# A change to a kernel

A Trainium2 kernel in raw Bass. Each change is traced through the code before it is run; then its result is given, and at the end why.

## The inputs

From the reference program:

~~~python
kernel_name = 'mk_vit_tower_d1_tok_img1024_r4_ebd50e'
~~~

The reference program's inputs, by name, type and shape:

~~~text
x: float32 [64, 3, 256, 256]
L0_tok_scharr: float32 [2, 1, 3, 3]
L0_attn_w: float32 [256]
L0_attn_u: float32 [256]
L0_attn_time_mix_k: float32 [1, 1, 256]
L0_attn_time_mix_v: float32 [1, 1, 256]
L0_attn_time_mix_r: float32 [1, 1, 256]
L0_attn_Wk: float32 [256, 256]
L0_attn_Wv: float32 [256, 256]
L0_attn_Wr: float32 [256, 256]
L0_attn_Wo: float32 [256, 256]
L0_ffn_Wg: float32 [8, 256]
L0_ffn_ln_scale: float32 [8, 256]
L0_ffn_ln_bias: float32 [8, 256]
L0_ffn_W1: float32 [8, 256, 64]
L0_ffn_b1: float32 [8, 64]
L0_ffn_W2: float32 [8, 64, 256]
L0_ffn_b2: float32 [8, 256]
~~~

## The kernel

This version passes the check below. Parts that the changes do not touch are left out, as marked.

~~~python
import concourse.bass as bass
from concourse import mybir
from contextlib import ExitStack
F32 = mybir.dt.float32
F32R = mybir.dt.float32r
BF16 = mybir.dt.bfloat16
ALU = mybir.AluOpType
ACT = mybir.ActivationFunctionType
AXIS_X = mybir.AxisListType.X
GRAY_WEIGHTS = (0.2989, 0.587, 0.114)
LN_EPS = 1e-5
NEVER = -1e38
BONUS_CAP = 40.0
MASK_OUT = -float(2 ** 40)
GRAY, EDGE, WKV, PROJ, FFN = range(5)
RESULTS_AHEAD = 2
UNROLL = 4
class Step:
    def __init__(self, j, u, pairs):
        self.j, self.u, self.pairs = j, u, pairs
    def first(self):
        return isinstance(self.j, int) and UNROLL * self.j + self.u == 0
    def has(self, stage):
        return not isinstance(self.j, int) or 0 <= UNROLL * self.j + self.u - stage < self.pairs
    def buf(self, stage, n=2):
        return (self.u - stage) % n
    def count(self, stage, per_pair, k, back=0):
        v = self.j * (UNROLL * per_pair) + (per_pair * (self.u - stage - back) + k)
        return min(max(0, v), per_pair * self.pairs) if isinstance(v, int) else v
    def dma_count(self, stage, dmas, n=2, back=0):
        v = self.j * (UNROLL // n * 16 * dmas) + 16 * dmas * ((self.u - stage - back) // n + 1)
        return max(0, v) if isinstance(v, int) else v
    def results(self, k, back=0):
        return RESULTS_AHEAD + self.count(FFN, 2, k, back)
def vision_layer(nc, x, scharr, w, u, time_mix_k, time_mix_v, time_mix_r, Wk, Wv, Wr, Wo,
                 Wg, ln_scale, ln_bias, W1, b1, W2, b2, out):
    B, NCOL, T, D = x.shape
    E, _, H = W1.shape
    P = 128
    PAIRS = B // 2
    HALF = T // P
    CH = D // P
    NB = HALF * 2
    NM = E * H // P
    assert T == 256 and D == 256 and NCOL == 3 and E == 8 and E * H == 512
    assert PAIRS % UNROLL == 0 and PAIRS // UNROLL >= 2
    ROW_W, ROW_U, ROW_TM = 0, 2, (4, 6, 8)
    ROW_SCALE, ROW_BIAS, ROW_B1 = 10, 10 + E * CH, 10 + 2 * E * CH
    ROWS = ROW_B1 + NM
    x_planes = x.rearrange("n c h w -> (n c) h w")
    gray_halo_dram = nc.dram_tensor("gray_halo_dram", [2, P, D + 2], F32).ap()
    with ExitStack() as ctx:
        def sb(name, shape, dt=F32):
            return ctx.enter_context(nc.sbuf_tensor(name, shape, dt))
        def sem(name):
            return ctx.enter_context(nc.semaphore(name))
# ... lines 57 to 68 left out
        gate = sb("gate", [P, NB, T])
# ... lines 70 to 77 left out
        rwkv_hi, rwkv_lo = [sb(f"rwkv_{part}", [P, NB, T], F32R) for part in ("hi", "lo")]
# ... lines 79 to 96 left out
        ident = sb("ident", [P, P])
# ... lines 98 to 101 left out
        params = sb("params", [P, ROWS])
        w_hi, w_lo = [[sb(f"w_{n}_{p}", [P, CH, D], F32R) for n in "kvro"] for p in ("hi", "lo")]
        wg_parts = sb("wg_parts", [P, CH, 2 * E], F32R)
        w1_hi, w1_lo = [sb(f"w1_{n}", [P, CH, E * H], F32R) for n in ("hi", "lo")]
        b1_full = sb("b1_full", [P, NM])
# ... lines 107 to 118 left out
        scharr_lo = sb("scharr_lo", [P, 6], F32R)
        w_raw = [(gate, bonus)[i // 2][:, 2 * (i % 2):2 * (i % 2) + 2, :] for i in range(4)]
        wg_raw = edge[3][0:E, 0, :]
        params_raw = edge[3][0:ROWS, 1, 0:P]
        b2_raw = edge[3][:, 2, :]
        b2_rest = edge[3][:, 3, :]
        b2_mid = den_state[:, 0, 0:128].bitcast(BF16)
        w1_raw = hidden[:, 0:2, :, :].rearrange("p a b c -> p a (b c)")
        halo_planes = v_sb[:, 0:3, :]
        halo_gray = v_sb[:, 3, :]
        halo_hi, halo_lo = [t[:, 0, :, :].rearrange("p i t -> p (i t)")[:, 0:D + 2]
                            for t in (normed2_hi, normed2_lo)]
        w1_scaled = resid[0][:, :, :].rearrange("p (a b) d -> p a (b d)", a=CH)
        shift = normed2[:, 0:3, 0:P]
        band = normed[:, 0:3, :].rearrange("p a (b m) -> p (a b) m", b=2)
        bank = [ctx.enter_context(nc.psum_tensor(f"bank{i}", [P, 512], F32)) for i in range(8)]
        logits_parts = bank[7][:, 0:NB * 2 * E].rearrange("p (b e) -> p b e", b=NB)
        route_ps = bank[2][:, 0:256].bitcast(BF16)
        BANK_EDGE, BANK_WO, BANK_K, BANK_V, BANK_R = (0, 1, 2, 3), (4, 5), (6, 7), (0, 1), (7, 0)
        BANK_W = (5, 6, 4, 7)
        BANK_HIDDEN, BANK_NORMED2, BANK_Y, BANK_NORMED = (3, 4, 5, 6), (1, 2), (3, 4), (5, 6)
        params_ps, wg_ps, b1_ps = bank[0][:, 0:ROWS], bank[1][:, 0:CH * E], bank[2][:, 0:NM * E]
        planes_in = [sem(f"planes_in{i}") for i in range(2)]
        s_params_in, s_scharr_in, s_scharr_dj_in = sem("params_in"), sem("scharr_in"), sem("scharr_dj_in")
        s_w_in, s_wg_in, s_w1_in, s_w2_in = sem("w_in"), sem("wg_in"), sem("w1_in"), sem("w2_in")
        s_b2_in, s_halo_planes_in = sem("b2_in"), sem("halo_planes_in")
        s_cleared, s_built = sem("cleared"), sem("built")
        s_dve_setup, s_act_setup, s_pe_setup = sem("dve_setup"), sem("act_setup"), sem("pe_setup")
        halo_in = sem("halo_in")
        stored = [sem(f"stored{i}") for i in range(4)]
        s_red, s_red_green, s_gray, s_gray_hi, s_gray_lo = [sem(n) for n in (
            "red", "red_green", "gray_done", "gray_hi_done", "gray_lo_done")]
        s_edge_ps, s_abs, s_edge = sem("edge_ps"), sem("abs"), sem("edge_done")
        s_stats, s_moments, s_log_var, s_rstd = [[sem(f"{n}{i}") for i in range(2)] for n in (
            "stats", "moments", "log_var", "rstd")]
        s_normed, s_normed_ps, s_normed_t = sem("normed"), sem("normed_ps"), sem("normed_t")
        s_diff, s_mixed, s_proj_ps = sem("diff"), sem("mixed"), sem("proj_ps")
        s_mixed_hi, s_mixed_lo = sem("mixed_hi_done"), sem("mixed_lo_done")
        s_rwkv_hi, s_rwkv_lo = sem("rwkv_hi_done"), sem("rwkv_lo_done")
        s_v, s_gate = sem("v"), sem("gate")
        s_max, s_gap, s_fresh_arg, s_decay_arg, s_cap_arg, s_exps = [sem(n) for n in (
            "max_done", "gap_done", "fresh_arg", "decay_arg", "cap_arg", "exps")]
        s_den_state, s_den, s_fresh_v, s_num_state = [sem(n) for n in (
            "den_state_done", "den_done", "fresh_v_done", "num_state_done")]
        s_log_den, s_recip, s_bonus_v, s_num, s_gated, s_rwkv = [sem(n) for n in (
            "log_den", "recip", "bonus_v", "num", "gated", "rwkv_done")]
        s_wo_ps, s_resid = sem("wo_ps"), sem("resid_done")
        s_normed2, s_normed2_ps, s_normed2_hi, s_normed2_lo = [sem(n) for n in (
            "normed2_done", "normed2_ps", "normed2_hi_done", "normed2_lo_done")]
        s_shift = sem("shift")
        s_normed_i = (s_normed, s_normed2)
        s_logits_sum = sem("logits_sum")
        s_logits, s_best, s_hits, s_ranked, s_best_rank, s_route, s_route_ps, s_route_t = [sem(n) for n in (
            "logits", "best_done", "hits", "ranked", "best_rank_done", "route", "route_ps", "route_t")]
        s_hidden_ps, s_hidden, s_y_ps, s_result = [sem(n) for n in (
            "hidden_ps", "hidden_done", "y_ps", "result_done")]
        def run_steps(eng, step, setup_before={}):
            for i in range(UNROLL):
                if i in setup_before:
                    setup_before[i]()
                step(Step(0, i, PAIRS))
            if UNROLL in setup_before:
                setup_before[UNROLL]()
            with eng.Fori(1, PAIRS // UNROLL) as j:
                for i in range(UNROLL):
                    step(Step(j, i, PAIRS))
            for i in range(UNROLL):
                step(Step(PAIRS // UNROLL, i, PAIRS))
        block = ctx.enter_context(nc.Block())
        @block.sync
        def _(sp):
            def load_planes(j, c, buf):
                for half in range(HALF):
                    first = j * (UNROLL * 6) + 6 * c
                    src = x_planes[bass.ds(first, 6), half * P:(half + 1) * P, :]
                    sp.dma_start(planes[buf][:, 2 * half:2 * half + 2, :, :].rearrange("p i c w -> p (i c) w"),
                                 src.rearrange("n p w -> p n w")).then_inc(planes_in[buf], 16)
            for i in range(3):
                sp.dma_start(halo_planes[:, i, :], x[:, i, P - 1:P + 1, :].rearrange("n r w -> n r w")
                             ).then_inc(s_halo_planes_in, 16)
            sp.dma_start(scharr_all[:, :], scharr.rearrange("o i h w -> (o i h w)")
                         .partition_broadcast(P)).then_inc(s_scharr_in, 16)
            for i in range(3):
                sp.dma_start(scharr_dj[32 * i:32 * i + 3, :], scharr.rearrange("o i h w -> w (o i h)"),
                             allow_slow_non_contiguous=True).then_inc(s_scharr_dj_in, 16)
            rows = [(ROW_W, w.rearrange("(r c) -> r c", c=P)), (ROW_U, u.rearrange("(r c) -> r c", c=P))]
            rows += [(r, t.rearrange("a b (r c) -> (a b r) c", c=P))
                     for r, t in zip(ROW_TM, (time_mix_k, time_mix_v, time_mix_r))]
            rows += [(ROW_SCALE, ln_scale.rearrange("e (r c) -> (e r) c", c=P)),
                     (ROW_BIAS, ln_bias.rearrange("e (r c) -> (e r) c", c=P)),
                     (ROW_B1, b1.rearrange("e h -> (e h)").rearrange("(r c) -> r c", c=P))]
            sp.wait_ge(s_cleared, 1)
            for r, src in rows:
                sp.dma_start(params_raw[r:r + src.shape[0], :], src).then_inc(s_params_in, 16)
            load_planes(0, 0, 0)
            sp.dma_start(wg_raw, Wg).then_inc(s_wg_in, 16)
            for ct in range(CH):
                sp.dma_start(w1_raw[:, ct, :].rearrange("p (e h) -> p e h", e=E),
                             W1[:, ct * P:(ct + 1) * P, :].rearrange("e p h -> p e h")).then_inc(s_w1_in, 16)
            for src, dst in zip((Wk, Wv, Wr, Wo), w_raw):
                sp.dma_start(dst, src.rearrange("(a p) c -> p a c", p=P)).then_inc(s_w_in, 16)
            for i in range(3):
                sp.dma_start(b2_raw[32 * i:32 * i + E, :], b2).then_inc(s_b2_in, 16)
            sp.dma_start(w2_sb[:, :, :], W2.rearrange("e h d -> (e h) d").rearrange("(m p) d -> p m d", p=P)
                         ).then_inc(s_w2_in, 16)
            sp.wait_ge(s_cleared, 2)
            sp.wait_ge(s_dve_setup, 4)
            for i in range(4):
                part, rows = i // 2, slice(64 * (i % 2), 64 * (i % 2) + 64)
                sp.dma_start(gray_halo_dram[part, rows, :], (halo_hi, halo_lo)[part][rows, :].bitcast(F32)
                             ).then_inc(stored[i], 16)
            for i in range(4):
                sp.wait_ge(stored[i], 16)
            sp.wait_ge(s_built, 1)
            def step(at):
                if at.has(GRAY):
                    b = at.buf(GRAY)
                    sp.wait_ge(s_gray, at.count(GRAY, 1, 1, back=2))
                    if not at.first():
                        load_planes(at.j, at.u, b)
                    sp.wait_ge(s_edge_ps, at.count(GRAY, 4, 4, back=1))
                    for i, part in enumerate((0, 0, 1)):
                        row = at.j * (UNROLL * 4) + 4 * at.u
                        src = bass.AP(gray_halo_dram.tensor, part * P * (D + 2) + row * (D + 2),
                                      [[1, 3], [D + 2, 4], [1, D]])
                        dst = halo[32 * i:32 * i + 3, :, :, :].bitcast(F32).rearrange("p i r w -> p (i r) w")
                        sp.dma_start(dst, src).then_inc(halo_in, 16)
                if at.has(FFN):
                    b = at.buf(FFN, 4)
                    for half in range(HALF):
                        sp.wait_ge(s_result, at.results(half + 1))
                        first = at.j * (UNROLL * 2) + 2 * (at.u - FFN)
                        dst = out[bass.ds(first, 2), half * P:(half + 1) * P, :].rearrange("n p w -> p n w")
                        sp.dma_start(dst, edge[b][:, 2 * half:2 * half + 2, :]).then_inc(stored[b], 16)
            run_steps(sp, step)
            for i in range(4):
                sp.wait_ge(stored[i], 16 + 16 * HALF * PAIRS // 4)
        @block.gpsimd
        def _(pool):
            pool.memset(b2_raw, 0.0).then_inc(s_cleared, 1)
            for t in (halo_hi, halo_lo):
                pool.memset(t[:, 0:1].bitcast(F32), 0.0)
                pool.memset(t[:, D + 1:D + 2].bitcast(F32), 0.0)
            pool.memset(shift, 0.0).then_inc(s_cleared, 1)
            pool.wait_ge(s_cleared, 2)
            for di in range(3):
                pool.affine_select(out=shift[:, di, :], in_=shift[:, di, :], compare_op=ALU.not_equal, fill=1.0,
                                   base=1 - di, pattern=[[-1, P]], channel_multiplier=1).then_inc(s_cleared, 1)
            pool.memset(mask_rows[:, :], MASK_OUT).then_inc(s_cleared, 1)
            pool.wait_ge(s_cleared, 6)
            pool.affine_select(out=mask_rows[:, :], in_=mask_rows[:, :], compare_op=ALU.is_ge, fill=0.0,
                               base=96 * H, pattern=[[1, E * H]], channel_multiplier=-H).then_inc(s_cleared, 1)
            pool.wait_ge(s_cleared, 7)
            pool.affine_select(out=mask_rows[:, :], in_=mask_rows[:, :], compare_op=ALU.is_ge, fill=0.0,
                               base=H - 1 - 96 * H, pattern=[[-1, E * H]], channel_multiplier=H).then_inc(s_cleared, 1)
            pool.memset(halo[:, :, :, :].bitcast(F32), 0.0)
            for g in (gray_hi, gray_lo):
                pool.memset(g[:, :, 0:1].bitcast(F32), 0.0)
                pool.memset(g[:, :, D + 1:D + 2].bitcast(F32), 0.0)
            pool.memset(normed_t[:, :, 0:1], 0.0)
            pool.memset(max_state[:, :, 0:1], NEVER)
            for t in (fresh, decay):
                pool.memset(t[:, :, 0:1], 0.0)
            for e in range(E):
                pool.memset(descending[:, e:e + 1], float(E - e))
            pool.memset(cap[:, :], BONUS_CAP)
            pool.memset(eps[:, 0:1], LN_EPS)
            pool.memset(eps[:, 1:2], LN_EPS * LN_EPS)
            pool.memset(band_halo[:, :, :].bitcast(F32), 0.0)
            pool.memset(b2_parts[:, :], 0.0)
            pool.memset(route[:, :, :], 0.0).then_inc(s_built, 1)
        @block.vector
        def _(dve):
            own = [0]
            def done(ins):
                own[0] += 1
                ins.then_inc(s_dve_setup, 1)
                dve.wait_ge(s_dve_setup, own[0])
            dve.wait_ge(s_halo_planes_in, 48)
            done(dve.tensor_scalar(halo_gray, halo_planes[:, 0, :], GRAY_WEIGHTS[0], None, ALU.mult))
# ... lines 299 to 315 left out
            for i in range(3):
                rows = slice(32 * i, 32 * i + 3)
                dve.tensor_tensor(scharr_lo[rows, :], scharr_dj[rows, :], scharr_hi[rows, :].bitcast(F32),
                                  ALU.subtract)
            for di in range(3):
                for c in range(2):
                    for dj in range(3):
                        weight = scharr_all[:, 9 * c + 3 * di + dj:9 * c + 3 * di + dj + 1]
                        b = band[:, 3 * c + dj, :]
                        if di == 0:
                            ins = dve.tensor_scalar(b, shift[:, di, :], weight, None, ALU.mult)
                        else:
                            ins = dve.scalar_tensor_tensor(out=b, in0=shift[:, di, :], scalar=weight, in1=b,
                                                           op0=ALU.mult, op1=ALU.add)
                done(ins)
            done(dve.tensor_copy(band_hi[:, :, :], band))
            done(dve.tensor_tensor(band_lo[:, :, :], band, band_hi[:, :, :].bitcast(F32), ALU.subtract))
            dve.wait_ge(s_built, 1)
            for half, (col, di) in enumerate(((P - 1, 2), (0, 0))):
                for c in range(2):
                    for i, part in enumerate((scharr_hi, scharr_lo, scharr_hi)):
                        rows = slice(32 * i, 32 * i + 3)
                        ins = dve.tensor_copy(band_halo[rows, 2 * half + c, col:col + 1],
                                              part[rows, 3 * c + di:3 * c + di + 1].bitcast(F32))
            done(ins)
            dve.wait_ge(s_pe_setup, 1)
            done(dve.tensor_copy(params[:, :], params_ps))
            dve.wait_ge(s_pe_setup, 2)
            wg_t = wg_ps.rearrange("p (c e) -> p c e", c=CH)
            done(dve.tensor_copy(wg_parts[:, :, 0:E], wg_t))
            dve.tensor_tensor(wg_parts[:, :, E:2 * E], wg_t, wg_parts[:, :, 0:E].bitcast(F32), ALU.subtract)
            dve.wait_ge(s_pe_setup, 3)
            for m in range(NM):
                for i in range(2):
                    rows = slice(64 * i, 64 * i + 64)
                    col = m * E + 2 * m + i
                    ins = dve.tensor_tensor(b1_full[rows, m:m + 1], b1_ps[rows, col:col + 1],
                                            params[rows, ROW_B1 + m:ROW_B1 + m + 1], ALU.add)
            done(ins)
            assert own[0] == SETUP_CONV
            def setup_projections():
                dve.tensor_copy(best[:, 0:1], cap[:, :]).then_inc(s_result, RESULTS_AHEAD)
                dve.tensor_scalar(cap_less_u[:, :], params[:, ROW_U:ROW_U + CH], -1.0, BONUS_CAP,
                                  ALU.mult, ALU.add)
                dve.wait_ge(s_act_setup, 2)
                done(dve.tensor_scalar(neg_exp_w[:, :], exp_w[:, :], -1.0, None, ALU.mult))
                dve.wait_ge(s_pe_setup, 4)
                for i in range(4):
                    hi, lo = [t[i][:, :, :].rearrange("p a d -> p (a d)") for t in (w_hi, w_lo)]
                    scale = 0.5 if i == 3 else 1.0
                    done(dve.tensor_scalar(hi, bank[BANK_W[i]][:, :], scale, None, ALU.mult))
                    ins = dve.scalar_tensor_tensor(out=lo, in0=bank[BANK_W[i]][:, :], scalar=scale,
                                                   in1=hi.bitcast(F32), op0=ALU.mult, op1=ALU.subtract)
                done(ins)
                assert own[0] == SETUP_PROJECTIONS
            def setup_experts():
                for ct in range(CH):
                    cols = params[:, ROW_SCALE + ct:ROW_BIAS:CH]
                    done(dve.tensor_tensor(w1_scaled[:, ct, :].rearrange("p (e h) -> p e h", e=E),
                                           w1_raw[:, ct, :].rearrange("p (e h) -> p e h", e=E),
                                           cols.unsqueeze(2).to_broadcast([P, E, H]), ALU.mult))
                done(dve.tensor_copy(w1_hi[:, :, :], w1_scaled))
                done(dve.tensor_tensor(w1_lo[:, :, :], w1_scaled, w1_hi[:, :, :].bitcast(F32), ALU.subtract))
                dve.wait_ge(s_b2_in, 48)
                b2_high = b2_parts[:, :]
                done(dve.tensor_copy(b2_mid, b2_raw))
                done(dve.tensor_tensor(b2_rest, b2_raw, b2_mid, ALU.subtract))
                done(dve.tensor_copy(b2_high[0:E, :], b2_mid[0:E, :]))
                done(dve.tensor_copy(b2_mid, b2_rest))
                done(dve.tensor_copy(b2_high[32:32 + E, :], b2_mid[32:32 + E, :]))
                done(dve.tensor_tensor(b2_rest, b2_rest, b2_mid, ALU.subtract))
                done(dve.tensor_copy(b2_high[64:64 + E, :], b2_rest[64:64 + E, :]))
                assert own[0] == SETUP_ALL
            def layer_norm_moments(i, src):
                for b in range(NB):
                    ins = dve.bn_stats(stats[i][:, b, :], src[:, b, :])
                ins.then_inc(s_stats[i], 1)
            def aggregate(i):
                for b in range(NB):
                    ins = dve.bn_aggr(moments[i][:, b, :], stats[i][:, b, :])
                ins.then_inc(s_moments[i], 1)
            def residual(half, at):
                dve.wait_ge(s_wo_ps, at.count(PROJ, 2, half + 1))
                dve.tensor_tensor(resid[at.buf(PROJ)][:, 2 * half:2 * half + 2, :], pair_view(bank[BANK_WO[half]]),
                                  edge[at.buf(PROJ, 4)][:, 2 * half:2 * half + 2, :], ALU.add
                                  ).then_inc(s_resid, 1)
            def edge_sum(half, at):
                dve.wait_ge(s_abs, at.count(EDGE, 4, 2 * half + 2))
                hh = edge[at.buf(EDGE, 4)][:, 2 * half:2 * half + 2, :].rearrange("p i w -> p (i w)")
                dve.tensor_tensor(hh, hh, abs_a[:, half, :], ALU.add).then_inc(s_edge, 1)
            def step(at):
                if at.has(FFN):
                    dve.wait_ge(s_logits, at.count(FFN, 1, 1))
                    dve.tensor_reduce(logits[:, :, :], logits_parts.rearrange("p b (n e) -> p b e n", n=2),
                                      AXIS_X, ALU.add).then_inc(s_logits_sum, 1)
                if at.has(EDGE):
                    edge_sum(0, at)
# ... lines 413 to 417 left out
                if at.has(WKV):
# ... lines 419 to 427 left out
                    for ct in range(CH):
                        dve.wait_ge(s_max, at.count(WKV, 2, 1 + ct))
                        dve.tensor_tensor(gap[:, 2 * ct:2 * ct + 2, :], pair_view(bank[BANK_K[ct]]),
                                          max_state[:, 2 * ct:2 * ct + 2, 0:T], ALU.subtract).then_inc(s_gap, 1)
                if at.has(EDGE):
                    dve.wait_ge(s_edge, at.count(EDGE, 2, 2))
# ... lines 434 to 465 left out
                if at.has(GRAY):
                    b = at.buf(GRAY)
                    dve.wait_ge(s_red, at.count(GRAY, 1, 1))
                    dve.scalar_tensor_tensor(out=gray[:, :, :], in0=planes[b][:, :, 1, :], scalar=GRAY_WEIGHTS[1],
                                             in1=gray[:, :, :], op0=ALU.mult, op1=ALU.add).then_inc(s_red_green, 1)
                if at.has(EDGE):
                    aggregate(0)
# ... lines 473 to 476 left out
                if at.has(EDGE):
                    dve.wait_ge(s_normed, at.count(EDGE, 1, 1, back=1))
                    dve.wait_ge(s_rstd[0], at.count(EDGE, 1, 1))
                    dve.scalar_tensor_tensor(out=neg_shift[:, :], in0=moments[0][:, :, 0], scalar=-1.0,
                                             in1=rstd[0][:, :], op0=ALU.mult, op1=ALU.mult).then_inc(s_shift, 1)
                if at.has(PROJ):
                    dve.wait_ge(s_rstd[1], at.count(PROJ, 1, 1))
# ... lines 484 to 488 left out
                if at.has(GRAY):
                    dve.wait_ge(s_red_green, at.count(GRAY, 1, 1))
                    dve.scalar_tensor_tensor(out=gray[:, :, :], in0=planes[at.buf(GRAY)][:, :, 2, :],
                                             scalar=GRAY_WEIGHTS[2], in1=gray[:, :, :],
                                             op0=ALU.mult, op1=ALU.add).then_inc(s_gray, 1)
                if at.has(WKV):
                    dve.wait_ge(s_exps, at.count(WKV, 3, 2))
                    dve.tensor_tensor_scan(flat(den_state), flat(decay), flat(fresh), 0.0,
                                           ALU.mult, ALU.add).then_inc(s_den_state, 1)
                    dve.wait_ge(s_v, at.count(WKV, 2, 2))
                    dve.wait_ge(s_den_state, at.count(WKV, 1, 1))
                    dve.tensor_tensor(fresh[:, :, 1:T + 1], fresh[:, :, 1:T + 1], v_sb[:, :, :],
                                      ALU.mult).then_inc(s_fresh_v, 1)
                    dve.wait_ge(s_exps, at.count(WKV, 3, 3))
                    dve.tensor_tensor(den[:, :, :], bonus[:, :, :], den_state[:, :, 0:T],
                                      ALU.add).then_inc(s_den, 1)
                    dve.tensor_tensor(bonus[:, :, :], bonus[:, :, :], v_sb[:, :, :], ALU.mult
                                      ).then_inc(s_bonus_v, 1)
                    dve.wait_ge(s_fresh_v, at.count(WKV, 1, 1))
                    dve.tensor_tensor_scan(flat(num_state), flat(decay), flat(fresh), 0.0,
                                           ALU.mult, ALU.add).then_inc(s_num_state, 1)
                    dve.wait_ge(s_num_state, at.count(WKV, 1, 1))
                    dve.wait_ge(s_bonus_v, at.count(WKV, 1, 1))
# ... lines 512 to 520 left out
                if at.has(WKV):
                    dve.wait_ge(s_num, at.count(WKV, 1, 1))
                    dve.wait_ge(s_gate, at.count(WKV, 2, 2))
                    dve.scalar_tensor_tensor(out=bonus[:, :, :], in0=gate[:, :, :], scalar=1.0, in1=bonus[:, :, :],
                                             op0=ALU.add, op1=ALU.mult).then_inc(s_gated, 1)
                if at.has(GRAY):
                    dve.wait_ge(s_gray_hi, at.count(GRAY, 1, 1))
                    dve.tensor_tensor(gray_lo[:, :, 1:D + 1], gray[:, :, :], gray_hi[:, :, 1:D + 1].bitcast(F32),
                                      ALU.subtract).then_inc(s_gray_lo, 1)
                if at.has(FFN):
                    dve.wait_ge(s_resid, at.count(FFN, 2, 2))
                    for half in range(HALF):
                        dve.wait_ge(s_y_ps, at.count(FFN, 2, half + 1))
                        dve.tensor_tensor(edge[at.buf(FFN, 4)][:, 2 * half:2 * half + 2, :],
                                          pair_view(bank[BANK_Y[half]]), resid[at.buf(FFN)][:, 2 * half:2 * half + 2, :],
                                          ALU.add).then_inc(s_result, 1)
                if at.has(WKV):
                    dve.wait_ge(s_gated, at.count(WKV, 1, 1))
                    dve.wait_ge(s_recip, at.count(WKV, 1, 1))
                    dve.tensor_tensor(rwkv, bonus[:, :, :], den[:, :, :], ALU.mult).then_inc(s_rwkv, 1)
                if at.has(EDGE):
                    dve.wait_ge(s_normed_t, at.count(EDGE, 2, 2))
                    dve.tensor_tensor(step_diff[:, :, :], normed_t[:, :, 1:T + 1], normed_t[:, :, 0:T],
                                      ALU.subtract).then_inc(s_diff, 1)
                if at.has(WKV):
                    dve.wait_ge(s_rwkv_hi, at.count(WKV, 1, 1))
# ... lines 547 to 557 left out
            def mix(i, at):
                for ct in range(CH):
                    seg = slice(2 * ct, 2 * ct + 2)
                    ins = dve.scalar_tensor_tensor(
                        out=mixed[i][:, seg, :], in0=step_diff[:, seg, :],
                        scalar=params[:, ROW_TM[i] + ct:ROW_TM[i] + ct + 1],
                        in1=normed_t[:, seg, 0:T], op0=ALU.mult, op1=ALU.add)
                ins.then_inc(s_mixed, 1)
            def mixed_rest(i, stage, at):
                dve.wait_ge(s_mixed_hi, at.count(stage, 3, i + 1))
                dve.wait_ge(s_proj_ps, at.count(stage, 6, 2 * i + 2, back=1))
                dve.tensor_tensor(mixed_lo[i][:, :, :], mixed[i], mixed_hi[i][:, :, :].bitcast(F32), ALU.subtract
                                  ).then_inc(s_mixed_lo, 1)
            def flat(t):
                return t[:, :, :].rearrange("p s t -> p (s t)")
            def pair_view(ps):
                return ps[:, :].rearrange("p (i w) -> p i w", i=2)
            run_steps(dve, step, {1: setup_projections, 2: setup_experts})
        @block.scalar
        def _(act):
            act.wait_ge(s_dve_setup, 3)
            act.activation(halo_hi[:, 1:D + 1], halo_gray, ACT.Copy).then_inc(s_act_setup, 1)
            act.wait_ge(s_dve_setup, SETUP_PARAMS)
            act.activation(exp_w[:, :], params[:, ROW_W:ROW_W + CH], ACT.Exp).then_inc(s_act_setup, 1)
            def reciprocal_std(i, stage, at):
                act.wait_ge(s_moments[i], at.count(stage, 1, 1))
                act.activation(log_var[i][:, :], moments[i][:, :, 1], ACT.Ln, bias=eps[:, i:i + 1],
                               scale=1.0 if i == 0 else 1.0 + LN_EPS).then_inc(s_log_var[i], 1)
                act.wait_ge(s_log_var[i], at.count(stage, 1, 1))
                act.activation(rstd[i][:, :], log_var[i][:, :], ACT.Exp, scale=-0.5).then_inc(s_rstd[i], 1)
            def absolute(half, at):
                b = at.buf(EDGE, 4)
                act.wait_ge(s_rwkv, at.count(PROJ, 1, 1))
                act.wait_ge(stored[b], 16 + at.dma_count(FFN, 2, n=4, back=1))
                for c, dst in enumerate((abs_a[:, half, :], edge[b][:, 2 * half:2 * half + 2, :]
                                         .rearrange("p i w -> p (i w)"))):
                    act.wait_ge(s_edge_ps, at.count(EDGE, 4, 2 * half + c + 1))
                    act.activation(dst, bank[BANK_EDGE[2 * half + c]][:, :], ACT.Abs).then_inc(s_abs, 1)
            def step(at):
                if at.has(EDGE):
                    absolute(0, at)
# ... lines 599 to 610 left out
                if at.has(WKV):
# ... lines 612 to 626 left out
                    act.wait_ge(s_fresh_arg, at.count(WKV, 1, 1))
                    act.activation(fresh[:, :, 1:T + 1], fresh[:, :, 1:T + 1], ACT.Exp, scale=-1.0).then_inc(s_exps, 1)
                    act.wait_ge(s_decay_arg, at.count(WKV, 1, 1))
                    act.activation(decay[:, :, 1:T + 1], decay[:, :, 1:T + 1], ACT.Exp, scale=-1.0
# ... lines 631 to 649 left out
                if at.has(FFN):
                    for m in range(NM):
                        act.wait_ge(s_hidden_ps, at.count(FFN, 4, m + 1))
                        act.activation(hidden[:, m, :, :], pair_view(bank[BANK_HIDDEN[m]]), ACT.Gelu,
                                       bias=b1_full[:, m:m + 1]).then_inc(s_hidden, 1)
                if at.has(WKV):
                    act.wait_ge(s_mixed_lo, at.count(WKV, 3, 3))
# ... lines 657 to 677 left out
                if at.has(WKV):
# ... lines 679 to 681 left out
                    act.wait_ge(s_log_den, at.count(WKV, 1, 1))
                    act.activation(den[:, :, :], den[:, :, :], ACT.Exp, scale=-1.0).then_inc(s_recip, 1)
                if at.has(EDGE):
                    act.wait_ge(s_mixed, at.count(EDGE, 3, 3, back=1))
                    for ct in range(CH):
                        act.wait_ge(s_normed_ps, at.count(EDGE, 2, ct + 1))
                        act.activation(normed_t[:, 2 * ct:2 * ct + 2, 1:T + 1], pair_view(bank[BANK_NORMED[ct]]),
                                       ACT.Copy).then_inc(s_normed_t, 1)
                if at.has(WKV):
                    act.wait_ge(s_wo_ps, at.count(PROJ, 2, 2))
# ... lines 692 to 696 left out
            def mixed_high(i, stage, at):
                act.wait_ge(s_proj_ps, at.count(stage, 6, 2 * i + 2, back=1))
                act.wait_ge(s_mixed, at.count(stage, 3, i + 1))
                act.activation(mixed_hi[i][:, :, :], mixed[i], ACT.Copy).then_inc(s_mixed_hi, 1)
            def gate_of(ct, at):
                act.wait_ge(s_proj_ps, at.count(WKV, 6, 5 + ct))
                act.activation(gate[:, 2 * ct:2 * ct + 2, :], pair_view(bank[BANK_R[ct]]), ACT.Tanh, scale=0.5
                               ).then_inc(s_gate, 1)
            def copy_v(ct, at):
                act.wait_ge(s_proj_ps, at.count(WKV, 6, 3 + ct))
                act.activation(v_sb[:, 2 * ct:2 * ct + 2, :], pair_view(bank[BANK_V[ct]]), ACT.Copy
                               ).then_inc(s_v, 1)
            def pair_view(ps):
                return ps[:, :].rearrange("p (i w) -> p i w", i=2)
            act.wait_ge(s_dve_setup, SETUP_CONV)
            run_steps(act, step, {2: lambda: act.wait_ge(s_dve_setup, SETUP_PROJECTIONS)})
        @block.tensor
        def _(pe):
            pe.wait_ge(s_dve_setup, SETUP_IDENT)
            pe.wait_ge(s_params_in, 16 * 8)
            pe.transpose(params_ps, params_raw, ident[0:ROWS, 0:ROWS]).then_inc(s_pe_setup, 1)
            pe.wait_ge(s_wg_in, 16)
            for ct in range(CH):
                ins = pe.transpose(wg_ps[:, ct * E:(ct + 1) * E], wg_raw[:, ct * P:(ct + 1) * P], ident[0:E, 0:E])
            ins.then_inc(s_pe_setup, 1)
            pe.wait_ge(s_w1_in, 32)
            pe.wait_ge(s_dve_setup, SETUP_PARAMS)
            for m in range(NM):
                for ct in range(CH):
                    ins = pe.matmul(b1_ps[:, m * E:(m + 1) * E], w1_raw[:, ct, m * P:(m + 1) * P],
                                    params[:, ROW_BIAS + ct:ROW_B1:CH], start=(ct == 0), stop=(ct == CH - 1))
            ins.then_inc(s_pe_setup, 1)
            pe.wait_ge(s_w_in, 64)
            for i in range(4):
                for ct in range(CH):
                    for dt in range(CH):
                        ins = pe.transpose(bank[BANK_W[i]][:, ct * D + dt * P:ct * D + (dt + 1) * P],
                                           w_raw[i][:, dt, ct * P:(ct + 1) * P], ident[:, :])
            ins.then_inc(s_pe_setup, 1)
            pe.wait_ge(s_dve_setup, SETUP_CONV)
            def before_experts():
                pe.wait_ge(s_w2_in, 16)
                pe.wait_ge(s_dve_setup, SETUP_ALL)
                pe.wait_ge(s_cleared, 8)
            def project(at, i, ct, dst):
                for kt in range(CH):
                    for n, (weights, part) in enumerate(((w_hi, mixed_hi), (w_lo, mixed_hi), (w_hi, mixed_lo))):
                        ins = pe.matmul(dst[:, :], weights[i][:, kt, ct * P:(ct + 1) * P],
                                        part[i][:, 2 * kt:2 * kt + 2, :].rearrange("p i t -> p (i t)"),
                                        start=(kt == 0 and n == 0), stop=(kt == CH - 1 and n == 2))
                ins.then_inc(s_proj_ps, 1)
            def step(at):
                if at.has(EDGE):
                    pe.wait_ge(s_gray_lo, at.count(EDGE, 1, 1))
                    pe.wait_ge(halo_in, at.count(EDGE, 48, 48))
                    for n in range(2 * HALF):
# ... lines 753 to 755 left out
                        elif n < 3:
                            pe.wait_ge(s_normed2_lo, at.count(PROJ, 2, n, back=1))
                        else:
                            pe.wait_ge(s_result, at.results(1, back=1))
                        ps = bank[BANK_EDGE[n]]
                        for dj in range(3):
                            for i, (weights, part) in enumerate(((band_hi, gray_hi), (band_lo, gray_hi),
                                                                 (band_hi, gray_lo))):
                                pe.matmul(ps[:, :], weights[:, 3 * c + dj, :],
# ... lines 765 to 768 left out
                if at.has(WKV):
                    pe.wait_ge(s_mixed_lo, at.count(WKV, 3, 1))
                    pe.wait_ge(s_normed_t, at.count(WKV, 2, 2))
                    project(at, 0, 0, bank[BANK_K[0]])
                    pe.wait_ge(s_gate, at.count(WKV, 2, 1, back=1))
# ... lines 774 to 780 left out
                if at.has(PROJ):
                    pe.wait_ge(s_rwkv_lo, at.count(PROJ, 1, 1))
                    pe.wait_ge(s_result, at.results(2, back=1))
                    output_projection(0, at)
                    pe.wait_ge(s_normed_t, at.count(EDGE, 2, 1, back=1))
                    output_projection(1, at)
                if at.has(FFN):
# ... lines 788 to 850 left out
                if at.has(PROJ):
                    pe.wait_ge(s_normed2_lo, at.count(PROJ, 2, 2))
                    pe.wait_ge(s_gate, at.count(WKV, 2, 1))
                    for half in range(HALF):
                        for i in range(2):
                            rows = slice(half * P, (half + 1) * P)
                            for kt in range(CH):
                                for n, part in enumerate((normed2_hi, normed2_lo)):
                                    ins = pe.matmul(logits_parts[:, 2 * half + i, :], part[:, kt, i, rows],
                                                    wg_parts[:, kt, :],
                                                    start=(kt == 0 and n == 0), stop=(kt == CH - 1 and n == 1))
                    ins.then_inc(s_logits, 1)
            def transposed(src, n, ct):
                for i in range(2):
                    for half in range(HALF):
                        col = i * T + half * P
                        ins = pe.transpose(bank[n][:, col:col + P], src[:, 2 * half + i, ct * P:(ct + 1) * P],
                                           ident[:, :])
                return ins
            def output_projection(half, at):
                for i in range(2):
                    for kt in range(CH):
                        for n, (part, weights) in enumerate(((rwkv_hi, w_hi), (rwkv_hi, w_lo), (rwkv_lo, w_hi))):
                            ins = pe.matmul(bank[BANK_WO[half]][:, i * D:(i + 1) * D],
                                            part[:, 2 * kt + i, half * P:(half + 1) * P], weights[3][:, kt, :],
                                            start=(kt == 0 and n == 0), stop=(kt == CH - 1 and n == 2))
                ins.then_inc(s_wo_ps, 1)
            run_steps(pe, step, {2: lambda: pe.wait_ge(s_dve_setup, SETUP_PROJECTIONS), UNROLL: before_experts})
SETUP_IDENT, SETUP_PARAMS, SETUP_CONV, SETUP_PROJECTIONS, SETUP_ALL = 6, 14, 16, 22, 33
_INS = ['x', 'L0_tok_scharr', 'L0_attn_w', 'L0_attn_u', 'L0_attn_time_mix_k', 'L0_attn_time_mix_v',
        'L0_attn_time_mix_r', 'L0_attn_Wk', 'L0_attn_Wv', 'L0_attn_Wr', 'L0_attn_Wo', 'L0_ffn_Wg',
        'L0_ffn_ln_scale', 'L0_ffn_ln_bias', 'L0_ffn_W1', 'L0_ffn_b1', 'L0_ffn_W2', 'L0_ffn_b2']
_OUTS = [((64, 256, 256), 'float32')]
def kernel(**inputs):
    import numpy as _np
    import concourse.bacc as _bacc
    from concourse import mybir as _mybir
    from concourse.bass_utils import run_bass_kernel_spmd as _run
    nc = _bacc.Bacc("TRN2", target_bir_lowering=False, num_devices=1)
    arrays, args = {}, []
    for name in _INS:
        a = _np.ascontiguousarray(inputs[name])
        arrays[f"in_{name}_dram"] = a
        args.append(nc.dram_tensor(f"in_{name}_dram", a.shape, _mybir.dt.from_np(a.dtype), kind="ExternalInput").ap())
    for i, (shape, dtype) in enumerate(_OUTS):
        dt = _mybir.dt.from_np(_np.dtype(dtype))
        args.append(nc.dram_tensor(f"out_{i}_dram", shape, dt, kind="ExternalOutput").ap())
    vision_layer(nc, *args)
    r = _run(nc, [arrays], core_ids=[0])
    got = tuple(r.results[0][f"out_{i}_dram"] for i in range(len(_OUTS)))
    return got[0]
~~~

## The check

Each version is built for the chip and then run in the instruction-level simulator with its race detector on. The run must end, and the outputs must be finite and agree with the reference within bounds. A version can fail by a data race, a semaphore race, a deadlock, NaN or inf, wrong values, a read of memory that it has not written, or a refusal by the build. The simulator fills memory that was never written with NaN and refuses most reads of bytes that still belong to an earlier tile.

## Change 1, to the kernel above

~~~diff
--- before.py
+++ after.py
@@ -137,9 +137,10 @@
         BANK_EDGE, BANK_WO, BANK_K, BANK_V, BANK_R = (0, 1, 2, 3), (4, 5), (6, 7), (0, 1), (7, 0)
         BANK_W = (5, 6, 4, 7)
         BANK_HIDDEN, BANK_NORMED2, BANK_Y, BANK_NORMED = (3, 4, 5, 6), (1, 2), (3, 4), (5, 6)
-        params_ps, wg_ps, b1_ps = bank[0][:, 0:ROWS], bank[1][:, 0:CH * E], bank[2][:, 0:NM * E]
+        params_ps, wg_ps, b1_ps = bank[0][:, 0:ROWS], bank[4][:, 0:CH * E], bank[4][:, 64:64 + NM * E]
         planes_in = [sem(f"planes_in{i}") for i in range(2)]
         s_params_in, s_scharr_in, s_scharr_dj_in = sem("params_in"), sem("scharr_in"), sem("scharr_dj_in")
+        s_wo_in = sem("wo_in")
         s_w_in, s_wg_in, s_w1_in, s_w2_in = sem("w_in"), sem("wg_in"), sem("w1_in"), sem("w2_in")
         s_b2_in, s_halo_planes_in = sem("b2_in"), sem("halo_planes_in")
         s_cleared, s_built = sem("cleared"), sem("built")
@@ -211,12 +212,12 @@
             for r, src in rows:
                 sp.dma_start(params_raw[r:r + src.shape[0], :], src).then_inc(s_params_in, 16)
             load_planes(0, 0, 0)
+            for i, (src, dst) in enumerate(zip((Wk, Wv, Wr, Wo), w_raw)):
+                sp.dma_start(dst, src.rearrange("(a p) c -> p a c", p=P)).then_inc(s_wo_in if i == 3 else s_w_in, 16)
             sp.dma_start(wg_raw, Wg).then_inc(s_wg_in, 16)
             for ct in range(CH):
                 sp.dma_start(w1_raw[:, ct, :].rearrange("p (e h) -> p e h", e=E),
                              W1[:, ct * P:(ct + 1) * P, :].rearrange("e p h -> p e h")).then_inc(s_w1_in, 16)
-            for src, dst in zip((Wk, Wv, Wr, Wo), w_raw):
-                sp.dma_start(dst, src.rearrange("(a p) c -> p a c", p=P)).then_inc(s_w_in, 16)
             for i in range(3):
                 sp.dma_start(b2_raw[32 * i:32 * i + E, :], b2).then_inc(s_b2_in, 16)
             sp.dma_start(w2_sb[:, :, :], W2.rearrange("e h d -> (e h) d").rearrange("(m p) d -> p m d", p=P)
@@ -340,18 +341,6 @@
             done(ins)
             dve.wait_ge(s_pe_setup, 1)
             done(dve.tensor_copy(params[:, :], params_ps))
-            dve.wait_ge(s_pe_setup, 2)
-            wg_t = wg_ps.rearrange("p (c e) -> p c e", c=CH)
-            done(dve.tensor_copy(wg_parts[:, :, 0:E], wg_t))
-            dve.tensor_tensor(wg_parts[:, :, E:2 * E], wg_t, wg_parts[:, :, 0:E].bitcast(F32), ALU.subtract)
-            dve.wait_ge(s_pe_setup, 3)
-            for m in range(NM):
-                for i in range(2):
-                    rows = slice(64 * i, 64 * i + 64)
-                    col = m * E + 2 * m + i
-                    ins = dve.tensor_tensor(b1_full[rows, m:m + 1], b1_ps[rows, col:col + 1],
-                                            params[rows, ROW_B1 + m:ROW_B1 + m + 1], ALU.add)
-            done(ins)
             assert own[0] == SETUP_CONV
             def setup_projections():
                 dve.tensor_copy(best[:, 0:1], cap[:, :]).then_inc(s_result, RESULTS_AHEAD)
@@ -359,15 +348,29 @@
                                   ALU.mult, ALU.add)
                 dve.wait_ge(s_act_setup, 2)
                 done(dve.tensor_scalar(neg_exp_w[:, :], exp_w[:, :], -1.0, None, ALU.mult))
-                dve.wait_ge(s_pe_setup, 4)
-                for i in range(4):
-                    hi, lo = [t[i][:, :, :].rearrange("p a d -> p (a d)") for t in (w_hi, w_lo)]
-                    scale = 0.5 if i == 3 else 1.0
-                    done(dve.tensor_scalar(hi, bank[BANK_W[i]][:, :], scale, None, ALU.mult))
-                    ins = dve.scalar_tensor_tensor(out=lo, in0=bank[BANK_W[i]][:, :], scalar=scale,
-                                                   in1=hi.bitcast(F32), op0=ALU.mult, op1=ALU.subtract)
+                dve.wait_ge(s_pe_setup, 2)
+                for i in range(3):
+                    split_weights(i, 1.0)
+                assert own[0] == SETUP_PROJECTIONS
+            def split_weights(i, scale):
+                hi, lo = [t[i][:, :, :].rearrange("p a d -> p (a d)") for t in (w_hi, w_lo)]
+                done(dve.tensor_scalar(hi, bank[BANK_W[i]][:, :], scale, None, ALU.mult))
+                done(dve.scalar_tensor_tensor(out=lo, in0=bank[BANK_W[i]][:, :], scalar=scale,
+                                              in1=hi.bitcast(F32), op0=ALU.mult, op1=ALU.subtract))
+            def setup_output_projection():
+                dve.wait_ge(s_pe_setup, 3)
+                split_weights(3, 0.5)
+                wg_t = wg_ps.rearrange("p (c e) -> p c e", c=CH)
+                done(dve.tensor_copy(wg_parts[:, :, 0:E], wg_t))
+                dve.tensor_tensor(wg_parts[:, :, E:2 * E], wg_t, wg_parts[:, :, 0:E].bitcast(F32), ALU.subtract)
+                for m in range(NM):
+                    for i in range(2):
+                        rows = slice(64 * i, 64 * i + 64)
+                        col = m * E + 2 * m + i
+                        ins = dve.tensor_tensor(b1_full[rows, m:m + 1], b1_ps[rows, col:col + 1],
+                                                params[rows, ROW_B1 + m:ROW_B1 + m + 1], ALU.add)
                 done(ins)
-                assert own[0] == SETUP_PROJECTIONS
+                assert own[0] == SETUP_ROUTER
             def setup_experts():
                 for ct in range(CH):
                     cols = params[:, ROW_SCALE + ct:ROW_BIAS:CH]
@@ -572,7 +575,7 @@
                 return t[:, :, :].rearrange("p s t -> p (s t)")
             def pair_view(ps):
                 return ps[:, :].rearrange("p (i w) -> p i w", i=2)
-            run_steps(dve, step, {1: setup_projections, 2: setup_experts})
+            run_steps(dve, step, {1: setup_projections, 2: setup_output_projection, 3: setup_experts})
         @block.scalar
         def _(act):
             act.wait_ge(s_dve_setup, 3)
@@ -712,28 +715,33 @@
             run_steps(act, step, {2: lambda: act.wait_ge(s_dve_setup, SETUP_PROJECTIONS)})
         @block.tensor
         def _(pe):
-            pe.wait_ge(s_dve_setup, SETUP_IDENT)
-            pe.wait_ge(s_params_in, 16 * 8)
-            pe.transpose(params_ps, params_raw, ident[0:ROWS, 0:ROWS]).then_inc(s_pe_setup, 1)
-            pe.wait_ge(s_wg_in, 16)
-            for ct in range(CH):
-                ins = pe.transpose(wg_ps[:, ct * E:(ct + 1) * E], wg_raw[:, ct * P:(ct + 1) * P], ident[0:E, 0:E])
-            ins.then_inc(s_pe_setup, 1)
-            pe.wait_ge(s_w1_in, 32)
-            pe.wait_ge(s_dve_setup, SETUP_PARAMS)
-            for m in range(NM):
-                for ct in range(CH):
-                    ins = pe.matmul(b1_ps[:, m * E:(m + 1) * E], w1_raw[:, ct, m * P:(m + 1) * P],
-                                    params[:, ROW_BIAS + ct:ROW_B1:CH], start=(ct == 0), stop=(ct == CH - 1))
-            ins.then_inc(s_pe_setup, 1)
-            pe.wait_ge(s_w_in, 64)
-            for i in range(4):
+            def transposed_weights(i):
                 for ct in range(CH):
                     for dt in range(CH):
                         ins = pe.transpose(bank[BANK_W[i]][:, ct * D + dt * P:ct * D + (dt + 1) * P],
                                            w_raw[i][:, dt, ct * P:(ct + 1) * P], ident[:, :])
+                return ins
+            pe.wait_ge(s_dve_setup, SETUP_IDENT)
+            pe.wait_ge(s_params_in, 16 * 8)
+            pe.transpose(params_ps, params_raw, ident[0:ROWS, 0:ROWS]).then_inc(s_pe_setup, 1)
+            pe.wait_ge(s_w_in, 48)
+            for i in range(3):
+                ins = transposed_weights(i)
             ins.then_inc(s_pe_setup, 1)
             pe.wait_ge(s_dve_setup, SETUP_CONV)
+            def before_projections():
+                pe.wait_ge(s_dve_setup, SETUP_PROJECTIONS)
+                pe.wait_ge(s_wo_in, 16)
+                transposed_weights(3)
+                pe.wait_ge(s_wg_in, 16)
+                for ct in range(CH):
+                    pe.transpose(wg_ps[:, ct * E:(ct + 1) * E], wg_raw[:, ct * P:(ct + 1) * P], ident[0:E, 0:E])
+                pe.wait_ge(s_w1_in, 32)
+                for m in range(NM):
+                    for ct in range(CH):
+                        ins = pe.matmul(b1_ps[:, m * E:(m + 1) * E], w1_raw[:, ct, m * P:(m + 1) * P],
+                                        params[:, ROW_BIAS + ct:ROW_B1:CH], start=(ct == 0), stop=(ct == CH - 1))
+                ins.then_inc(s_pe_setup, 1)
             def before_experts():
                 pe.wait_ge(s_w2_in, 16)
                 pe.wait_ge(s_dve_setup, SETUP_ALL)
@@ -875,8 +883,9 @@
                                             part[:, 2 * kt + i, half * P:(half + 1) * P], weights[3][:, kt, :],
                                             start=(kt == 0 and n == 0), stop=(kt == CH - 1 and n == 2))
                 ins.then_inc(s_wo_ps, 1)
-            run_steps(pe, step, {2: lambda: pe.wait_ge(s_dve_setup, SETUP_PROJECTIONS), UNROLL: before_experts})
-SETUP_IDENT, SETUP_PARAMS, SETUP_CONV, SETUP_PROJECTIONS, SETUP_ALL = 6, 14, 16, 22, 33
+            run_steps(pe, step, {2: before_projections, 3: lambda: pe.wait_ge(s_dve_setup, SETUP_ROUTER),
+                                 UNROLL: before_experts})
+SETUP_IDENT, SETUP_PARAMS, SETUP_CONV, SETUP_PROJECTIONS, SETUP_ROUTER, SETUP_ALL = 6, 14, 14, 21, 25, 36
 _INS = ['x', 'L0_tok_scharr', 'L0_attn_w', 'L0_attn_u', 'L0_attn_time_mix_k', 'L0_attn_time_mix_v',
         'L0_attn_time_mix_r', 'L0_attn_Wk', 'L0_attn_Wv', 'L0_attn_Wr', 'L0_attn_Wo', 'L0_ffn_Wg',
         'L0_ffn_ln_scale', 'L0_ffn_ln_bias', 'L0_ffn_W1', 'L0_ffn_b1', 'L0_ffn_W2', 'L0_ffn_b2']
~~~

### Trace

1. The diff, hunk by hunk.
 - `wg_ps` moves to bank 4 columns 0:16 and `b1_ps` to bank 4 columns 64:96; `params_ps` stays in bank 0. New semaphore `s_wo_in`.
 - SP loads the four weights before Wg and W1; Wo signals `s_wo_in`.
 - DVE loses the wg and b1 blocks from setup. `setup_projections` splits weights 0..2 after `s_pe_setup` 2.
 - New `setup_output_projection` (bank 7 for Wo, bank 4 for wg and b1) runs before DVE step 2; `setup_experts` moves to before step 3.
 - PE transposes weights 0..2 in setup; `before_projections` runs ahead of step 2; the `SETUP_ROUTER` wait stands before step 3. The constants change.

2. Do the counts agree? `SETUP_CONV` was 16 with two `done` calls now removed, so 14. `setup_projections` adds one for `neg_exp_w` and 3×2 for the splits: 21. The output setup adds 2, then `wg_parts`, then the last b1 add: 25. `setup_experts` has 2+1+1+7 = 11: 36. All asserts hold. `s_pe_setup` is 1 after params, 2 after weights 0..2, 3 after b1; the waits for 1, 2 and 3 match.

3. DMA counts. `s_w_in` receives 3×16 = 48 and PE waits 48. `s_wo_in` receives 16 from one DMA. Each wait is for the full total of its semaphore, so neither can be met early by partial completions. Raw Wg still follows SP's `s_cleared` wait.

4. Does moving setup close a cycle? DVE before step 2 waits for `s_pe_setup` 3, which PE gives after its step 1. PE there needs `SETUP_PROJECTIONS` (21), reached before DVE step 1, and three DMAs that wait only on `s_cleared`. At steps 0 and 1 only GRAY and EDGE are active, and the printed PE waits are met by DVE steps 0 and 1. No cycle appears in the printed lines.

5. Staging buffers that now live longer.
 - `wg_raw` and `b2_raw` lie in `edge[3]`. `at.buf(EDGE, 4)` is (u−1)%4, so `edge[3]` is first used at u=4, where `absolute` waits `s_rwkv` ≥ 2. That comes from DVE step 3, after `setup_experts`.
 - `w1_scaled` is `resid[0]`, first used by PROJ at u=3; DVE does `setup_experts` just before that.
 - `w1_raw` is in `hidden`, written by FFN at u=4 after PE's `SETUP_ALL` wait.
 - `b2_mid` is in `den_state`, which DVE step 2 now uses earlier. The reader `den = bonus + den_state` is on DVE and its `s_den` work precedes, covered by DVE's own wait for `s_bonus_v` in step 2; the step 3 scan rewrites all of `den_state`. The skipped `den_state` declaration does not matter for that.

6. `w_raw[3]` is `bonus[:, 2:4, :]`. PE reads it in `before_projections`; DVE's step 2 follows its `s_pe_setup` 3 wait. The `gate` raws are read earlier, and `gate_of` writes after step 2 projections. These close.

7. Bank 4. Weight 2 was transposed there; both `split_weights(2)` reads are `done` and lie under 21, for which PE waits before writing wg and b1. The b1 groups are opened one after another; the Trainium skill (PSUM) says `first_mm` clears bits, not data, over the bank, so the finished wg columns and earlier groups stay. At step 2 the bank lists in use are 0..3 (EDGE), 6/7, 0/1, 7/0, 5/6 (NORMED); 4 waits for PROJ at u=3, behind `SETUP_ROUTER`. Closed.

8. Bank 7. `BANK_W[3]` is 7, and DVE reads it twice in `split_weights(3, 0.5)`, counted 22 and 23. The next PE users are `BANK_K = (6, 7)` and `BANK_R = (7, 0)`, both WKV, and WKV is first active at u=2. Before the change PE waited for `SETUP_PROJECTIONS` at entry 2, and that covered the Wo split. Now the same wait covers only weights 0..2, and the wait for 25 comes at entry 3. What holds PE's step 2 write to bank 7 back from DVE's reads?

9. Running PE at u=2: after `ins.then_inc(s_pe_setup, 1)`, EDGE waits `s_gray_lo` ≥ 2 and `halo_in` ≥ 96, both fed by DVE step 1 and SP. Edge n=3 waits `s_result` ≥ 2, supplied in `setup_projections`; n<3 waits clamp to 0. Then WKV waits `s_mixed_lo` ≥ 1 and `s_normed_t` ≥ 2 (ACT step 1), projects into bank 6, and waits `s_gate` with 2·(2−2−1)+1 = −1, clamped to 0. That `s_gate` wait is the guard for bank 7's R use, so `project(at, 0, 1, bank[BANK_K[1]])` follows, in the left-out lines 774 to 780.

10. Only `s_mixed_lo` ≥ 1 could order it. Its increment is in `mixed_rest(0, …)`, whose call is left out. `mixed_rest(i, stage, at)` takes a stage, as does `mixed_high`, which points to calls with both EDGE and WKV. The first part, needed at the head of PE's WKV, fits the EDGE call at the end of DVE step 1, just after `s_diff`. There it precedes `setup_output_projection` in DVE's queue, and so gives PE no order after the Wo split. If the call stood in lines 419 to 427 of step 2, DVE's own order would close the question.

11. On the first reading, DVE ends step 1, releases `s_mixed_lo`, and then starts two 512-column reads of bank 7; PE meanwhile runs the six matmuls into bank 6 and goes on to bank 7. Nothing in the printed lines joins the two. The Trainium skill (PSUM) states that a TensorE write and a VectorE read of one bank and quadrant must be guarded by semaphore, as the hardware does not arbitrate. An overwritten bank 7 would also spoil the Wo split.

12. Remaining: `wg_parts` and `w_hi[3]` are read at PE step 3, behind 25; `b1_full` is read by ACT at u=4 after `s_hidden_ps`. These hold.

13. Forecast: counts, banks 4 to 6 and the staging buffers should hold. Bank 7 is the weak place: PE's K projection at step 2 is likely unordered with DVE's Wo split, to be reported as a data race. The doubt is the left-out call of `mixed_rest(0, …)`.

Verdict before the run: it fails with a data race (chance of passing: 27 in 100).

### Result

The version failed with a data race.

~~~text
PsumBankConflict: PSUM bank conflict (core 0): PE WRITE(bank7) and the earlier DVE READ(bank7) both use PSUM bank 7, partitions 0-31, and nothing orders them: the earlier instruction is DVE instruction #84 and engine PE is only synchronized with DVE instructions through #81.
Prior Instruction I-512 : DVE TensorScalarPtr wait:S[dve_setup]>=22 out=[dt.float32r@w_o_lo_set:[[512, 128], [1, 512]]] in=[dt.float32@bank7_set:[[512, 128], [1, 512]], 0.5, dt.float32@w_o_hi_set:[[512, 128], [1, 512]]] op0=AluOpType.mult reverse0=False op1=AluOpType.subtract reverse1=False apply_transpose=False is_tensor_scalar_addr=False is_scalar_tensor_tensor=True is_tensor_tensor_scan=False negate_second_output=False  update:S[dve_setup]++1
Current Instruction I-2723 :  PE Matmult wait:S[gate]>=0 out=[dt.float32@bank7_set:[[512, 128], [1, 512]]] in=[dt.float32r@mixed_k_hi_set:[[1024, 128], [1, 512]], dt.float32r@w_k_hi_set+128:[[512, 128], [1, 128]]] start_tensor_calc=True stop_tensor_calc=False tile_size=(128, 128) tile_position=(0, 0) 
~~~

## Trying a fix

Steps 8 to 11 found this. DVE instruction #84, waiting S[dve_setup]>=22, is the lo half of `split_weights(3, 0.5)` reading bank7; PE, synchronized only through #81, writes bank7 for `BANK_K[1]` under S[gate]>=0. One repair is to make PE wait for the Wo split before that write.

~~~diff
--- before.py
+++ after.py
@@ -779,4 +779,5 @@
                     pe.wait_ge(s_normed_t, at.count(WKV, 2, 2))
                     project(at, 0, 0, bank[BANK_K[0]])
+                    pe.wait_ge(s_dve_setup, SETUP_ROUTER)
                     pe.wait_ge(s_gate, at.count(WKV, 2, 1, back=1))
                     if at.has(FFN):
~~~

PE reaches its first bank7 projection only after count 25, which includes both Wo reads at 22 and 23. DVE needs only `s_pe_setup` 3 there, given before PE step 2, so no cycle should form unless the left-out end of DVE step 1 needs more of PE step 2. Later waits for 25 are already met. The remaining risk is a second race hidden so far, perhaps around `bonus`, `den_state` or bank 4; the printed orders look closed. Chance of passing: 85 in 100.

The patched version passed the check.

The run confirms that PE's wait for 25 before the bank 7 projection removes the reported conflict and forms no cycle; the patched version was not run on a chip. It cures the fault with somewhat more order than needed: 23 covers both Wo reads, while 25 also holds PE for the wg and b1 work, and the wait recurs in each later WKV step. Change 1 stays whole.

## Why change 1 failed

The deciding rule comes from the Trainium skill's PSUM page and the message: accesses by two engines to one bank and quadrant need a semaphore between them. In the kernel before the change both Wo reads lay under count 22, which PE awaited at entry 2. On a chip overlap would collide, but 36 printed EDGE matmuls come first, so whether it strikes is unclear (not run).

The trace in hindsight. Step 8 decided it, asking what holds PE's step 2 write to bank 7 back from DVE's reads; step 9 reached the matmul behind the clamped `s_gate` wait. Step 4 credits DVE steps 0 and 1 with all the printed PE waits, which is too wide: at step 1 `halo_in` comes from SP, and `s_result` ≥ 2 comes from `setup_projections`. It also counts three DMAs where PE's three waits cover four: Wo, Wg and two for W1.

Step 10 guessed where `mixed_rest(0, …)` is called; the message settles that `s_mixed_lo` ≥ 1 gives no order after the Wo split. Step 9's clamp for n = 0 and its placing of the bank 7 projection rested on left-out lines; the message confirms the latter. Step 11's spoiled split was not run. The patched version passed, so the check found no second fault behind this one.

To carry over. When setup work is moved past an engine's wait, list each PSUM bank that the moved accesses use, and find the first later access to the same bank and quadrant by another engine. Some wait at or before that access must order it after the moved work, directly or through a chain of other waits.
